# A change to a kernel

A Trainium2 kernel in raw Bass. Each change is traced through the code before it is run; then its result is given, and at the end why.

## The inputs

From the reference program:

~~~python
kernel_name = 'mk_adaln_ffn_d1_seqx_r8_1971d6'
~~~

The reference program's inputs, by name, type and shape:

~~~text
x: float32 [32, 128, 128]
fside_BxS_0: float32 [32, 128]
itok_BxSxS_0_4: int32 [32, 128, 128]
fside_BxSxS_0: float32 [32, 128, 128]
cond_2048: float32 [32, 256]
mask_BxS_ff1: float32 [32, 128]
mask_BxS_ff0: float32 [32, 128]
L0_cond_init_mem: float32 [1, 128]
L0_cond_w_qin: float32 [128, 128]
L0_cond_b_qin: float32 [128]
L0_cond_w_pl: float32 [128, 128]
L0_cond_b_pl: float32 [128]
L0_cond_w_pc: float32 [128, 128]
L0_cond_b_pc: float32 [128]
L0_cond_w_q: float32 [128, 384]
L0_cond_b_q: float32 [128]
L0_cond_w_k: float32 [128, 384]
L0_cond_b_k: float32 [128]
L0_cond_w_v: float32 [128, 384]
L0_cond_b_v: float32 [128]
L0_cond_w_pk: float32 [128, 128]
L0_cond_b_pk: float32 [128]
L0_cond_w_pv: float32 [128, 128]
L0_cond_b_pv: float32 [128]
L0_cond_w_mu: float32 [128, 256]
L0_cond_b_mu: float32 [128]
L0_cond_w_cb: float32 [128, 256]
L0_cond_b_cb: float32 [128]
L0_ffn_in_proj_w: float32 [384, 128]
L0_ffn_in_proj_b: float32 [384]
L0_ffn_out_proj_w: float32 [128, 128]
L0_ffn_out_proj_b: float32 [128]
L0_ffn_ln1_g: float32 [128]
L0_ffn_ln1_b: float32 [128]
L0_ffn_ln2_g: float32 [128]
L0_ffn_ln2_b: float32 [128]
L0_ffn_w_group: float32 [128, 4]
L0_ffn_b_group: float32 [4]
L0_ffn_w_expert: float32 [4, 128, 2]
L0_ffn_b_expert: float32 [4, 2]
L0_ffn_w1: float32 [8, 128, 256]
L0_ffn_b1: float32 [8, 256]
L0_ffn_w2: float32 [8, 256, 128]
L0_ffn_b2: float32 [8, 128]
~~~

## The kernel

This version passes the check below. Parts that the changes do not touch are left out, as marked.

~~~python
from contextlib import ExitStack
import numpy as np
import concourse.bass as bass
from concourse import mybir
F32 = mybir.dt.float32
BF16 = mybir.dt.bfloat16
I32 = mybir.dt.int32
ALU = mybir.AluOpType
ACT = mybir.ActivationFunctionType
AX_X = mybir.AxisListType.X
B, N, D = 32, 128, 128
TOK = B * N
GB = 4
G = B // GB
GT = GB * N
T_ITER = 4
TYPES = 4
ALPHA = 0.2
BIG = float(2.0 ** 53)
NPART = 3
QK = 2 * TYPES
GROUPS_E, EXPERTS, FF = 4, 8, 256
LOGITS = GROUPS_E + EXPERTS
WCOLS = {}
# ... lines 25 to 31 stand in the diff
        at += n
# ... lines 33 to 39 left out
NR = 920
HEADS = 16
HD = D // HEADS
VW = HD + 1
STRIP = 32
ROWS_R = D // STRIP
PER_R = HEADS // ROWS_R
VROW = 192
VPITCH = 176
# ... lines 49 to 56 left out
DUMMY = EXPERTS * REGION
# ... lines 58 to 68 stand in the diff
NC = _constants()
WORK = 17024
def shape_constants():
    c = np.zeros((128, NC), np.float32)
    at = {n: c[:, a:b] for n, (a, b) in CCOLS.items()}
# ... lines 74 to 80 left out
    at["half"][:] = -0.5
    at["before"][:] = np.triu(np.ones((128, 128)), 1)
# ... lines 83 to 93 stand in the diff
        def sem(name):
            return ctx.enter_context(nc.semaphore(name))
        x_t = sb("x_t", [128, TOK])
        ctx_t = sb("ctx_t", [128, TOK])
        w = sb("w", [128, NW])
        cst = sb("cst", [128, NC])
        rowv = sb("rowv", [128, NR])
# ... lines 101 to 103 left out
        room_w = sb("room_w", [128, WORK])
        penalty = room_p[:, :].bitcast(BF16).rearrange("p (b i m) -> p b i m", b=B, i=TYPES)
        pl_t = room_v[:, 0:TOK]
        adj_s = ctx_t[:, :].bitcast(I32)
# ... lines 108 to 130 left out
        mask_b = A(128, TOK)
        qkx = A(128, B, T_ITER, QK)
        w_v = A(128, 2, GB, 2, D + QK)
        ck_w2 = A(128, T_ITER * B, TYPES)
        bk_w2 = A(128, T_ITER * B * TYPES)
        key_fold = A(128, 3, T_ITER, B, TYPES)
        kbias = A(128, T_ITER, B, TYPES)
        shared = used["a"]
        w_x = A(128, B, D + TYPES + T_ITER * TYPES)
        used["a"] = shared
        plpc = A(128, 2, GT)
# ... lines 142 to 146 left out
        b2_at = used["a"]
        prob_t = A(128, GB, N)
        msg_s = A(128, GT)
        ctx_raw = A(128, GT)
# ... lines 151 to 159 left out
        ck = sb("ck", [128, T_ITER * B])
        cv = sb("cv", [128, T_ITER, B])
        bq_w1 = sb("bq_w1", [128, TYPES])
        query_fold = sb("query_fold", [128, 3, TYPES])
        qbias = sb("qbias", [128, TYPES])
# ... lines 165 to 195 left out
        id_s = sb("id_s", [128, B], I32)
# ... lines 197 to 237 left out
        t_base = sb("t_base", [128, LATER])
# ... lines 239 to 245 stand in the diff
        w1_r = Cf(128, 4, W1ROW)
# ... lines 247 to 258 left out
        ones_h = sb("ones_h", [128, 128], BF16)
# ... lines 260 to 268 stand in the diff
        def R(name):
            a, b = RCOLS[name]
            return rowv[:, a:b]
        def bank(name, shape, dt=F32):
            return ctx.enter_context(nc.psum_tensor(name, shape, dt))
        SC = bank("SC", [128, ROWS_R, GT])
        ST = bank("ST", [128, ROWS_R, GT])
        four = lambda ap: ap.rearrange("p (a n) -> p a n", a=4)
        TB = [four(SC[:, b, :]) for b in range(GB)]
        wide_v = ST[:, 0:2, :].rearrange("p r c -> p (r c)")
        V = wide_v[:, 0:GB * VPITCH].rearrange("p (a c) -> p a c", c=VPITCH)
        SEL = wide_v[:, GB * VPITCH:2 * GT].bitcast(BF16)
        PT = M = four(ST[:, 2, :])
        PC = U = ST[:, 3, :]
        M0, PT0, PC0 = four(ST[:, 0, :]), four(ST[:, 1, :]), ST[:, 2, :]
        VX = SC[:, 2:4, :].rearrange("p r (a c) -> p (r a) c", c=256)
        X0, X1 = ST[:, 0, :], ST[:, 1, :]
        OT = SC[:, 0, :]
        OQ = SC[:, 1, :]
        MT = SC[:, 2, 0:GT // 2].bitcast(BF16)
# ... lines 289 to 292 left out
        HT = [ST[:, 0, 0:FF], SC[:, 0, 0:FF]]
        YB = [ST[:, 3, 0:D], SC[:, 3, 0:D]]
# ... lines 295 to 308 stand in the diff
        (pc_done, plpc_done, wv_ready, v_done, qk_done, hi_done, res1_done, mid_done, parts_done,
         v_evac, sel_done, sel_copied, placed, t_done, red_done, top_done, shift_done, leaky_done, exp_done,
         inv_done, prob_done, pt_done, pt_evac, msg_done, msg_evac, mu_done, ctx_done) = (sem(n) for n in (
# ... lines 312 to 314 left out
             "pt_evac", "msg_done", "msg_evac", "mu_done", "ctx_done"))
        sems = {}
        def S(name):
# ... lines 318 to 324 stand in the diff
            g, b = divmod(u, GB)
# ... lines 326 to 335 left out
            return name if p < G - 2 else "last_" + name
# ... lines 337 to 347 stand in the diff
            return t + (g + k) // G, (g + k) % G
        def vx_out(copy, eng, read, pair):
            eng.wait_ge(vx_mm, pair + 1)
            bs = slice(2 * pair, 2 * pair + 2)
            vb = VX[:, 2 * (pair % 2):2 * (pair % 2) + 2, :]
            copy(vx[:, bs, :], vb[:, :, 0:D])
            copy(qkx[:, bs, :, 0:TYPES], vb[:, :, D:D + TYPES].unsqueeze(2).broadcast_to([128, 2, T_ITER, TYPES]))
            copy(qkx[:, bs, :, TYPES:QK], vb[:, :, D + TYPES:D + TYPES * (1 + T_ITER)]
                 .rearrange("p b (t i) -> p b t i", i=TYPES)).then_inc(read, 1)
        block = ctx.enter_context(nc.Block())
# ... lines 358 to 371 stand in the diff
                sp.dma_start(sorted_rows[e * REGION:(e + 1) * REGION, :].rearrange("(p r) c -> p r c", p=N),
                             pad_row.unsqueeze(1).broadcast_to([N, REGION // N, ROW])).then_inc(S("padded"), 16)
            sp.dma_start(sorted_rows[DUMMY:DUMMY + N, :], pad_row).then_inc(S("padded"), 16)
# ... lines 375 to 410 left out
        def _(pool):
            pool.memset(spread[:, :, :, :], 0.0).then_inc(S("spread_ready"), 1)
            pool.wait_ge(S("spread_ready"), 1)
            rows_of = lambda ap: ap[:, :, :, 0:NPART * QK].rearrange("p k b (n j) -> p k b n j", j=QK)
            pool.memset(rows_of(spread)[:, 0, :, :, TYPES], 1.0).then_inc(S("spread_ready"), 1)
            pool.memset(units[:, :], 1.0).then_inc(S("spread_ready"), 1)
# ... lines 417 to 426 stand in the diff
            for par in range(2):
# ... lines 428 to 449 stand in the diff
                pool.wait_ge(parts_done, s + 1)
                queries = parts[:, :, :, 0:TYPES]
                pool.tensor_tensor(rows_of(spread)[:, 0, :, :, 0:TYPES], queries,
# ... lines 453 to 464 stand in the diff
                pool.tensor_tensor(ctx_t[:, cols], ctx_raw[:, :], mask_b[:, cols], ALU.mult).then_inc(ctx_done, 1)
            def step(t, g):
                s = t * G + g
                if ahead(t, g, 5):
                    pool.wait_ge(v_done, s + 4)
# ... lines 470 to 480 stand in the diff
            for par in range(2):
                ones = v_a[:, par, :, 0:HEADS * VW].rearrange("p b (h c) -> p b h c", c=VW)[:, :, :, HD]
                pool.memset(ones, 1.0).then_inc(S("va_ones"), 1)
# ... lines 484 to 487 left out
                pool.tensor_tensor(rstd[:, :], ve[:, :], C("half"), ALU.pow).then_inc(S("rstd_ready"), 1)
# ... lines 489 to 600 left out
        def _(pe):
            flat = "p a n -> p (a n)"
            pe.wait_ge(in_w, 16)
            pe.matmul(U[:, 0:B], W("qin"), w[:, WCOLS["fside"][0]:WCOLS["fside"][1]], start=True, stop=True)\
                .then_inc(z_chain, 1)
# ... lines 606 to 652 stand in the diff
                pe.wait_ge(wv_ready, s + 1)
                if not (isinstance(s, int) and s == 0):
# ... lines 655 to 663 stand in the diff
                                   w_v[:, g % 2, b, 1, :], start=False, stop=b in (2, 3))
                mm.then_inc(v_done, 1)
            def turn_parts(s):
                pe.wait_ge(placed, 2 * s + 2)
                pe.wait_ge(v_evac, s + 1)
                if not (isinstance(s, int) and s == 0):
                    pe.wait_ge(sel_copied, s)
                for k in range(1 + TYPES):
                    mm = pe.transpose(SEL[:, k * N:(k + 1) * N], spread[:, k, :, :].rearrange("p b r -> p (b r)"),
                                      ident_h[:, :])
                mm.then_inc(sel_done, 1)
# ... lines 675 to 687 left out
            def turn(s):
                pe.wait_ge(prob_done, s + 1)
                pe.wait_ge(msg_evac, s + 1)
                for b in range(GB):
                    mm = pe.transpose(PT[:, b, :], prob[:, b, :], C("ident"))
                mm.then_inc(pt_done, 1)
            def message(s, g):
                pe.wait_ge(pt_evac, s + 1)
                pe.wait_ge(v_evac, s + 1)
                for b in range(GB):
                    mm = pe.matmul(M[:, b, :], v_s[:, g % 4, b, :], prob_t[:, b, :], start=True, stop=True)
# ... lines 699 to 735 stand in the diff
            penalties(2, 2)
# ... lines 737 to 743 stand in the diff
                update_message(s, g)
                if last_round and g == G - 4:
                    pe.wait_ge(v_evac, STEPS)
                    pe.wait_ge(qk_done, STEPS)
                    pe.wait_ge(S("u_out"), STEPS - G + 2)
                    cond(0, X0)
                if ahead(t, g, 1):
# ... lines 751 to 757 stand in the diff
                    value(0, X0)
                    pe.wait_ge(S("query_ready"), 1)
                    pe.wait_ge(S("u_out"), STEPS - G + 3)
                    cond(1, X1)
                if last_round and g == G - 2:
                    scores(0)
                if ahead(t, g, 3):
# ... lines 765 to 770 stand in the diff
                    turn_parts(s + 4)
                if last_round and g == G - 4:
                    pe.wait_ge(sel_copied, STEPS)
                    query(0, X1)
                    key(0, X0)
# ... lines 776 to 999 left out
            for k in range(SLOTS + LAST - 1):
                rest(k)
                t = k - 4
                if 0 <= t < SLOTS:
# ... lines 1004 to 1010 stand in the diff
                        pe.wait_ge(S("res_ready"), t - 1)
                    pe.matmul(YB[t % 2], ones_h[0:NPART, :], b2_h[:, bass.ds(e * D, D)], start=True, stop=False)
                    pe.wait_ge(S("ht_ready"), t + 1)
                    for f in range(2):
                        mm = pe.matmul(YB[t % 2], ht_s[:, t % 2, f * N:(f + 1) * N],
# ... lines 1016 to 1047 left out
        def _(dve):
# ... lines 1049 to 1054 left out
            dve.scalar_tensor_tensor(elu_s[:, :], elu_z[:, :], 0.0, elu_e[:, :], ALU.max, ALU.add).then_inc(z_chain, 1)
            dve.wait_ge(z_chain, 5)
# ... lines 1057 to 1131 stand in the diff
                                  qkx[:, g * GB:(g + 1) * GB, bass.ds(t, 1), :].rearrange("p b t j -> p (b t) j"),
# ... lines 1133 to 1161 left out
                dve.reciprocal(inv[:, :], total[:, :]).then_inc(inv_done, 1)
# ... lines 1163 to 1185 stand in the diff
                if ahead(t, g, 2):
# ... lines 1187 to 1198 stand in the diff
                for i in range(PER_R):
                    dve.tensor_scalar(k_m[:, 0, i, :], k_s[:, 0, :], C("hmask")[:, i:i + 1], None, ALU.mult)\
# ... lines 1201 to 1349 left out
            def rows_x(p):
                row = rows[:, p % 2, :, D:2 * D]
                dve.wait_ge(S(f"in_rows{p % 2}"), 16 * (p // 2 + 1))
# ... lines 1353 to 1359 stand in the diff
            dve.tensor_copy(ones_h[:, :], C("ones")).then_inc(S("halves_ready"), 1)
            dve.tensor_copy(base_h[:, :], C("base")).then_inc(S("halves_ready"), 1)
# ... lines 1362 to 1533 left out
        def _(act):
# ... lines 1535 to 1564 stand in the diff
                for b in range(GB):
# ... lines 1566 to 1584 left out
            def parts_turned(s):
                act.wait_ge(sel_done, s + 1)
                if not (isinstance(s, int) and s == 0):
# ... lines 1588 to 1603 stand in the diff
            parts_turned(2)
            probabilities_out(0)
            exps(1)
            message_out(0, 0, 0)
# ... lines 1608 to 1614 stand in the diff
                if last_round and g == G - 4:
                    cond_out(0, X0)
                if ahead(t, g, 1):
                    probabilities_out(s + 1)
                if ahead(t, g, 2):
                    exps(s + 2)
                if ahead(t, g, 1):
                    message_out(s + 1, *after(t, g, 1))
                if ahead(t, g, 2):
                    probabilities(s + 2)
                if last_round and g == G - 4:
                    query_out(0, X1)
                    key_out(0, X0)
                if last_round and g == G - 3:
                    cond_out(1, X1)
# ... lines 1630 to 1773 left out
    cols = np.zeros((128, 24), np.float32)
# ... lines 1775 to 1789 left out
    rowvecs = np.concatenate([f["in_proj_b"][2 * D:], f["out_proj_b"], np.zeros(LOGITS, np.float32), f["ln1_g"], f["ln1_b"], f["ln2_g"],
                              f["ln2_b"], f["b_group"], f["b_expert"].reshape(-1), c["b_v"]]).reshape(1, NR)
# ... lines 1792 to 1804 left out
~~~

## The check

Each version is built for the chip and then run in the instruction-level simulator with its race detector on. The run must end, and the outputs must be finite and agree with the reference within bounds. A version can fail by a data race, a semaphore race, a deadlock, NaN or inf, wrong values, a read of memory that it has not written, or a refusal by the build. The simulator fills memory that was never written with NaN and refuses most reads of bytes that still belong to an earlier tile. The race detector takes semaphore waits and drains, with what follows from them, as order. Queue order serves between TensorE's matmuls and transposes, except in the row-tile case below; on another engine it does not order a compute instruction's write after an earlier compute instruction's read, whatever the distance. It also counts as data races, when nothing orders them, two engines on one PSUM bank and 32-partition quadrant, reads included; two matmuls from different row tiles of one tiling mode into one bank and quadrant; and two Pool instructions in which different Q7 cores both read or both write the same 16 partitions, the cores being counted from each operand's start partition. A wait on an engine's compute instruction covers its earlier compute instructions. Most reads of SBUF or PSUM bytes last written under another tensor's name are refused, padding included.

## Change 1, to the kernel above

~~~diff
--- before.py
+++ after.py
@@ -25,7 +25,7 @@
 def _columns():
     at = 0
     for name, n in (("bias", 24), ("fside", B), ("qin", D), ("qt", T_ITER * D), ("pk", D), ("pv", D),
-                    ("w1t", TYPES), ("w2t", TYPES), ("wk", 3 * D), ("wq", 3 * D), ("v", 3 * D), ("pl", D), ("pc", D),
+                    ("w1t", TYPES), ("w2t", TYPES), ("pl", D), ("wk", 3 * D), ("wq", 3 * D), ("v", 3 * D), ("pc", D),
                     ("mu", 2 * D), ("cb", 2 * D), ("wi", 3 * D), ("wo", D), ("wog", LOGITS),
                     ("gate", LOGITS), ("wow", D)):
         WCOLS[name] = (at, at + n)
@@ -58,11 +58,12 @@
 W1ROW = FF + FF // 128
 FAR = 1 << 20
 EPS = 1e-5
+FIRST_COLS = ((0, D + TYPES), (D + TYPES, 2 * D + TYPES), (2 * D + TYPES, 3 * D + TYPES), (3 * D + TYPES, 3 * D + 2 * TYPES))
 CCOLS = {}
 def _constants():
     at = 0
     for name, n in (("ident", 128), ("gdir", LOGITS), ("ones", 128), ("hmask", PER_R), ("pref", 4), ("iota", 8), ("base", 8), ("half", 4), ("before", 128),
-                    ("start", 32), ("upto", 64), ("tile", 40), ("less", NPART - 1)):
+                    ("start", 32), ("upto", 64), ("tile", 40)):
         CCOLS[name] = (at, at + n)
         at += n
     return at
@@ -83,11 +84,10 @@
     at["start"][:] = np.arange(32) * N
     at["upto"][:] = np.tril(np.ones((8, 8))).reshape(-1)
     at["tile"][:] = np.arange(40)
-    for n in range(1, NPART):
-        at["less"][n:, n - 1] = -1.0
     return c
 def build(nc, x, xT, adj, mask, weights, rowvecs, consts, ids, w1, w2, b2, out):
     sorted_rows = nc.dram_tensor("sorted_rows", (DUMMY + N, ROW), F32, kind="Internal").ap()
+    b2_rows = nc.dram_tensor("b2_rows", (NPART, EXPERTS * D), BF16, kind="Internal").ap()
     with ExitStack() as ctx:
         def sb(name, shape, dt=F32):
             return ctx.enter_context(nc.sbuf_tensor(name, shape, dt))
@@ -239,7 +239,11 @@
         row_i = sb("row_i", [128, SLOTS], I32)
         exp_i = sb("exp_i", [128, SLOTS], I32)
         w1_s, w2_s = x_t[:, 0:EXPERTS * W1ROW], ctx_t[:, 0:EXPERTS * FF]
-        b2_s = room_w[0:NPART, b2_at:b2_at + EXPERTS * D]
+        b2_s = room_w[0:EXPERTS, b2_at:b2_at + D]
+        b2_p = room_w[0:EXPERTS, b2_at + D:b2_at + D + NPART * D // 2].bitcast(BF16).rearrange("p (n d) -> p n d", n=NPART)
+        init_m = ctx_raw[:, 0:D]
+        first = ck_w2[:, :, :].rearrange("p a i -> p (a i)")
+        v_row, key_row, mu_row, pc_col = (first[:, a:b] for a, b in FIRST_COLS)
         qt_at, wk_at = WCOLS["qt"][0], WCOLS["wk"][0]
         b2_h = w[0:NPART, qt_at:qt_at + EXPERTS * D // 2].bitcast(BF16)
         pad_row = w[:, wk_at:wk_at + ROW]
@@ -260,9 +264,9 @@
         def W(name, c=0, n=D):
             a = WCOLS[name][0] + c * D
             return w[:, a:a + n]
-        def bias(name):
+        def bias(name, n=1):
             a = WCOLS["bias"][0] + BIAS[name]
-            return w[:, a:a + 1]
+            return w[:, a:a + n]
         def C(name):
             a, b = CCOLS[name]
             return cst[:, a:b]
@@ -295,14 +299,12 @@
         HBANK = [ST[:, 0, :], SC[:, 0, :]]
         def fillers(t):
             return 3 if t < 2 else 1 if t < FIRST + 2 else 0
-        in_w, in_w2, in_x, in_adj, in_mask, in_c, in_bv = (sem(n) for n in (
-            "in_w", "in_w2", "in_x", "in_adj", "in_mask", "in_c", "in_bv"))
-        (z_chain, cmd_mm, cmd_ready, ck_mm, ck_ready,
-         cv_ready, ckw2_ready, bqw1_ready, fold_mm, fold_ready, kbias_mm,
-         kbias_ready, qbias_ready, consts_ready, wx_ready, wv_const) = (sem(n) for n in (
-             "z_chain", "cmd_mm", "cmd_ready",
-             "ck_mm", "ck_ready", "cv_ready", "ckw2_ready", "bqw1_ready", "fold_mm",
-             "fold_ready", "kbias_mm", "kbias_ready", "qbias_ready",
+        in_w, in_w2, in_x, in_x2, in_adj, in_mask, in_rest, in_c, in_bv = (sem(n) for n in (
+            "in_w", "in_w2", "in_x", "in_x2", "in_adj", "in_mask", "in_rest", "in_c", "in_bv"))
+        (z_chain, cmd_ready,          ckw2_ready, bqw1_ready, setup_mm, fold_ready,          kbias_ready, qbias_ready, consts_ready, wx_ready, wv_const) = (sem(n) for n in (
+             "z_chain", "cmd_ready",
+             "ckw2_ready", "bqw1_ready", "setup_mm",
+             "fold_ready", "kbias_ready", "qbias_ready",
              "consts_ready", "wx_ready", "wv_const"))
         pl_mm, pl_done, vx_mm, vx_act, vx_dve, pen_done = (sem(n) for n in (
             "pl_mm", "pl_done", "vx_mm", "vx_act", "vx_dve", "pen_done"))
@@ -318,7 +320,11 @@
             if name not in sems:
                 sems[name] = sem(name)
             return sems[name]
+        CMD_MM, PK_MM, PV_MM, QUERY_MM, KBIAS_MM, QBIAS_MM, FIRST_MM = 1, 2, 3, 5, 8, 9, 10
+        FOLD_MM = (4, 6, 7)
+        CK_OUT, CV_OUT = T_ITER + 1, T_ITER + 2
         STEPS = T_ITER * G
+        HALF = TOK // 2
         LEAD = 2
         FLOW = range(-LEAD, B + 1)
         def group(u, back):
@@ -337,11 +343,17 @@
         def nth(p):
             return p + 1 if p < G - 2 else p - G + 3
         def rounds(eng, step):
-            with eng.Fori(0, T_ITER - 1) as t:
+            for g in range(G):
+                step(0, g)
+            with eng.Fori(1, T_ITER - 1) as t:
                 for g in range(G):
                     step(t, g)
             for g in range(G):
                 step(T_ITER - 1, g)
+        def closing(t):
+            return isinstance(t, int) and t == T_ITER - 1
+        def opens(s):
+            return isinstance(s, int) and s < G
         def ahead(t, g, k):
             return not isinstance(t, int) or t * G + g + k < STEPS
         def after(t, g, k):
@@ -358,14 +370,20 @@
         @block.sync
         def _(sp):
             sp.dma_start(w[:, 0:NW_FIRST], weights[:, 0:NW_FIRST]).then_inc(in_w, 16)
+            sp.dma_start(x_t[:, 0:HALF], xT[:, 0:HALF]).then_inc(in_x, 16)
             sp.dma_start(cst[:, :], consts).then_inc(in_c, 16)
             sp.dma_start(w[:, NW_FIRST:NW], weights[:, NW_FIRST:NW]).then_inc(in_w2, 16)
+            sp.dma_start(x_t[:, HALF:TOK], xT[:, HALF:TOK]).then_inc(in_x2, 16)
+            sp.dma_start(mask_b[:, 0:2 * GT], mask[:, 0:2 * GT].broadcast_to([128, 2 * GT])).then_inc(in_mask, 16)
+            sp.dma_start(rowv[:, :], rowvecs.broadcast_to([128, NR])).then_inc(in_bv, 16)
             sp.dma_start(adj_s[:, :], adj).then_inc(in_adj, 16)
-            sp.dma_start(x_t[:, :], xT).then_inc(in_x, 16)
-            sp.dma_start(mask_b[:, :], mask.broadcast_to([128, TOK])).then_inc(in_mask, 16)
-            sp.dma_start(rowv[:, :], rowvecs.broadcast_to([128, NR])).then_inc(in_bv, 16)
-            sp.dma_start(b2_s, b2.broadcast_to([NPART, EXPERTS * D])).then_inc(in_bv, 16)
-            sp.dma_start(id_s[:, :], ids).then_inc(in_bv, 16)
+            sp.dma_start(mask_b[:, 2 * GT:TOK], mask[:, 2 * GT:TOK].broadcast_to([128, TOK - 2 * GT])).then_inc(in_rest, 16)
+            sp.dma_start(b2_s, b2.rearrange("o (e d) -> (o e) d", e=EXPERTS)).then_inc(in_rest, 16)
+            sp.dma_start(id_s[:, :], ids).then_inc(in_rest, 16)
+            sp.wait_ge(S("b2_parts"), 5)
+            sp.dma_start(b2_rows.rearrange("n (e d) -> e n d", e=EXPERTS), b2_p).then_inc(S("b2_moved"), 16)
+            sp.wait_ge(S("b2_moved"), 16)
+            sp.dma_start(b2_h, b2_rows).then_inc(S("b2_moved"), 16)
             sp.wait_ge(S("spread_ready"), 5 + TYPES)
             sp.wait_ge(msg_done, 1)
             for e in range(EXPERTS):
@@ -417,10 +435,9 @@
             for i in range(TYPES):
                 pool.memset(rows_of(spread)[:, 1 + i, :, :, i], 1.0).then_inc(S("spread_ready"), 1)
             pool.wait_ge(S("u_out"), 1)
-            pool.wait_ge(fold_ready, 2)
-            pool.wait_ge(msg_evac, 1)
             pool.tensor_copy(w_x[:, :, D:D + TYPES],
                              query_fold[:, 0, :].unsqueeze(1).broadcast_to([128, B, TYPES])).then_inc(wx_ready, 1)
+            pool.wait_ge(fold_ready, 1)
             for t in range(T_ITER):
                 pool.tensor_copy(w_x[:, :, D + TYPES * (1 + t):D + TYPES * (2 + t)],
                                  key_fold[:, 0, t, :, :]).then_inc(wx_ready, 1)
@@ -428,22 +445,41 @@
                 pool.tensor_copy(w_v[:, par, :, :, D:D + TYPES],
                                  query_fold[:, 1:3, :].unsqueeze(1).broadcast_to([128, GB, 2, TYPES]))\
                     .then_inc(S("wv_query"), 1)
+            pool.wait_ge(fold_ready, 2)
+            pool.wait_ge(msg_evac, 1)
             def key_columns(t, g):
                 pool.tensor_copy(w_v[:, g % 2, :, :, D + TYPES:D + QK],
                                  key_fold[:, 1:3, bass.ds(t, 1), g * GB:(g + 1) * GB, :]
                                  .rearrange("p c t b i -> p (t b) c i")).then_inc(wv_ready, 1)
             key_columns(0, 0)
             key_columns(0, 1)
-            pool.memset(pad_row, 0.0).then_inc(S("spread_ready"), 1)
-            pool.wait_ge(S("spread_ready"), 4 + TYPES)
-            pool.memset(pad_row[:, 2 * D + 1:2 * D + 2].bitcast(I32), FAR).then_inc(S("spread_ready"), 1)
-            pool.wait_ge(in_bv, 48)
-            for g in range(G):
+            def first_products(g):
+                cols = slice(g * GT, (g + 1) * GT)
+                if g < 2:
+                    pool.wait_ge(in_mask, 16)
+                    pool.wait_ge(vx_mm, 2 * g + 2)
+                else:
+                    pool.wait_ge(v_done, g - 1)
+                    pool.wait_ge(in_rest, 48)
+                pool.tensor_scalar(plpc[:, g % 2, :], mask_b[:, cols], pc_col[:, 0:1], bias("pc"), ALU.mult, ALU.add)\
+                    .then_inc(S("pc_ready"), 1)
+                pool.wait_ge(S("pc_ready"), g + 1)
+                pool.wait_ge(pl_done, g + 1)
+                pool.tensor_tensor(plpc[:, g % 2, :], plpc[:, g % 2, :], pl_t[:, cols], ALU.mult).then_inc(plpc_done, 1)
+            def add_bias(g):
                 pool.wait_ge(vx_act, g + 1)
                 pool.wait_ge(vx_dve, g + 1)
                 bs = slice(g * GB, (g + 1) * GB)
                 pool.tensor_tensor(vx[:, bs, :], vx[:, bs, :], R("bv").unsqueeze(1).broadcast_to([128, GB, D]), ALU.add)\
                     .then_inc(S("vx_ready"), 1)
+            def bias_parts():
+                pool.wait_ge(in_rest, 48)
+                pool.tensor_copy(b2_p[:, 0, :], b2_s).then_inc(S("b2_parts"), 1)
+                for n in range(1, NPART):
+                    pool.wait_ge(S("b2_parts"), 2 * n - 1)
+                    pool.tensor_tensor(b2_s, b2_s, b2_p[:, n - 1, :], ALU.subtract).then_inc(S("b2_parts"), 1)
+                    pool.wait_ge(S("b2_parts"), 2 * n)
+                    pool.tensor_copy(b2_p[:, n, :], b2_s).then_inc(S("b2_parts"), 1)
             def place(s):
                 if not (isinstance(s, int) and s == 0):
                     pool.wait_ge(sel_done, s)
@@ -453,12 +489,26 @@
                                    units[:, :].rearrange("p (b n i) -> p b n i", b=GB, n=NPART), ALU.mult)                    .then_inc(placed, 1)
                 pool.tensor_copy(rows_of(spread)[:, 1:1 + TYPES, :, :, TYPES],
                                  parts[:, :, :, TYPES:QK].rearrange("p b n i -> p i b n")).then_inc(placed, 1)
+            pool.wait_ge(S("first_ready"), 1)
+            first_products(0)
+            pool.wait_ge(in_bv, 16)
+            add_bias(0)
+            first_products(1)
             pool.wait_ge(S("spread_ready"), 3 + TYPES)
             place(0)
+            add_bias(1)
             for k in range(2, 5):
                 pool.wait_ge(v_done, k - 1)
                 key_columns(0, k)
                 place(k - 1)
+                first_products(k)
+                add_bias(k)
+                if k == 2:
+                    bias_parts()
+            pool.memset(pad_row, 0.0).then_inc(S("spread_ready"), 1)
+            pool.wait_ge(S("spread_ready"), 4 + TYPES)
+            pool.memset(pad_row[:, 2 * D + 1:2 * D + 2].bitcast(I32), FAR).then_inc(S("spread_ready"), 1)
+            pool.wait_ge(pen_done, 2 * TYPES)
             def masked_context(s, t, g):
                 pool.wait_ge(S("u_out"), s + 2)
                 cols = slice(g * GT, (g + 1) * GT)
@@ -470,11 +520,14 @@
                     key_columns(*after(t, g, 5))
                 if ahead(t, g, 4):
                     place(s + 4)
-                if not isinstance(t, int):
+                if opens(s) and opens(s + 5):
+                    first_products(s + 5)
+                    add_bias(s + 5)
+                if not closing(t):
                     pool.wait_ge(t_done, s + 4)
                     masked_context(s, t, g)
             rounds(pool, step)
-            pool.wait_ge(ctx_done, STEPS)
+            pool.wait_ge(ctx_done, STEPS - G)
             pool.memset(v_a[:, :, :, :], 0.0).then_inc(S("va_zero"), 1)
             pool.memset(nmp[:, :, :, :], 0.0).then_inc(S("va_zero"), 1)
             pool.wait_ge(S("va_zero"), 1)
@@ -606,47 +659,63 @@
             pe.wait_ge(z_chain, 6)
             for t in range(T_ITER):
                 mm = pe.matmul(M0[:, t, 0:B], W("qt", t), q_base[:, :], start=True, stop=True)
-            mm.then_inc(cmd_mm, 1)
+            mm.then_inc(setup_mm, 1)
+            def local(g):
+                if g >= 2:
+                    pe.wait_ge(pl_done, g - 1)
+                pe.wait_ge(in_x if g < G // 2 else in_x2, 16)
+                pe.matmul(TB[g % 2][:, :, :].rearrange(flat), W("pl"), x_t[:, g * GT:(g + 1) * GT],
+                          start=True, stop=True).then_inc(pl_mm, 1)
+            def x_values(g):
+                for b in range(g * GB, (g + 1) * GB):
+                    if b % 2 == 0 and b >= GB:
+                        pe.wait_ge(vx_act if b % GB == 0 else vx_dve, b // GB)
+                    mm = pe.matmul(VX[:, b % GB, 0:D + TYPES * (1 + T_ITER)], x_t[:, b * N:(b + 1) * N], w_x[:, b, :],
+                                   start=True, stop=True)
+                    if b % 2:
+                        mm.then_inc(vx_mm, 1)
+            local(0)
             pe.wait_ge(cmd_ready, T_ITER)
             cmds = cmd[:, :, :].rearrange("p t b -> p (t b)")
-            pe.matmul(PT0[:, 0, :], W("pk"), cmds, start=True, stop=True).then_inc(ck_mm, 1)
-            pe.matmul(U[:, 0:N], W("pv"), cmds, start=True, stop=True).then_inc(ck_mm, 1)
+            pe.matmul(PT0[:, 0, :], W("pk"), cmds, start=True, stop=True).then_inc(setup_mm, 1)
+            pe.matmul(U[:, 0:N], W("pv"), cmds, start=True, stop=True).then_inc(setup_mm, 1)
+            local(1)
+            folds = ck_w2[:, :, :].rearrange("p a i -> p (a i)")
+            def fold(c, bk):
+                pe.matmul(bk[:, :, :].rearrange(flat), W("wk", c), folds, start=True, stop=True).then_inc(setup_mm, 1)
             pe.wait_ge(in_w2, 16)
             pe.wait_ge(ckw2_ready, 1)
-            folds = ck_w2[:, :, :].rearrange("p a i -> p (a i)")
-            for c, bk in enumerate((TB[0], TB[1], M0)):
-                pe.matmul(bk[:, :, :].rearrange(flat), W("wk", c), folds, start=True, stop=True).then_inc(fold_mm, 1)
-            pe.wait_ge(cv_ready, 1)
+            fold(0, M0)
             for c in range(3):
-                mm = pe.matmul(U[:, TYPES * c:TYPES * (c + 1)], W("wq", c),
+                mm = pe.matmul(PC0[:, TYPES * c:TYPES * (c + 1)], W("wq", c),
                                w[:, WCOLS["w1t"][0]:WCOLS["w1t"][1]], start=True, stop=True)
-            mm.then_inc(fold_mm, 1)
-            pe.wait_ge(in_c, 16)
-            pe.wait_ge(ck_ready, 1)
-            pe.wait_ge(ckw2_ready, 2)
-            pe.matmul(PT0[:, :, :].rearrange(flat), C("ones"), bk_w2[:, :], start=True, stop=True).then_inc(kbias_mm, 1)
-            pe.wait_ge(bqw1_ready, 1)
-            pe.matmul(PC0[:, 0:TYPES], C("ones"), bq_w1[:, :], start=True, stop=True).then_inc(kbias_mm, 1)
-            pe.wait_ge(in_x, 16)
-            pe.wait_ge(fold_ready, 2)
-            for g in range(G):
-                if g >= 2:
-                    pe.wait_ge(pl_done, g - 1)
-                pe.matmul(TB[g % 2][:, :, :].rearrange(flat), W("pl"), x_t[:, g * GT:(g + 1) * GT],
-                          start=True, stop=True).then_inc(pl_mm, 1)
+            mm.then_inc(setup_mm, 1)
+            local(2)
+            fold(1, PT0)
             pe.wait_ge(wx_ready, 1 + T_ITER)
             pe.wait_ge(wv_const, 4)
-            for b in range(B):
-                if b % 2 == 0 and b >= GB:
-                    pe.wait_ge(vx_act if b % GB == 0 else vx_dve, b // GB)
-                mm = pe.matmul(VX[:, b % GB, 0:D + TYPES * (1 + T_ITER)], x_t[:, b * N:(b + 1) * N], w_x[:, b, :],
-                               start=True, stop=True)
-                if b % 2:
-                    mm.then_inc(vx_mm, 1)
+            x_values(0)
+            pe.wait_ge(fold_ready, 1)
+            fold(2, M0)
+            pe.wait_ge(in_c, 16)
+            pe.wait_ge(ckw2_ready, 2)
+            pe.wait_ge(fold_ready, 2)
+            pe.matmul(PT0[:, :, :].rearrange(flat), C("ones"), bk_w2[:, :], start=True, stop=True).then_inc(setup_mm, 1)
+            pe.wait_ge(S("u_out"), 1)
+            pe.wait_ge(bqw1_ready, 1)
+            pe.matmul(PC0[:, 0:TYPES], C("ones"), bq_w1[:, :], start=True, stop=True).then_inc(setup_mm, 1)
+            pe.wait_ge(cmd_ready, CV_OUT)
+            pe.wait_ge(S("init_ready"), 2)
+            (va, vb), (ka, kb), (ma, mb), (pa, pb) = FIRST_COLS
+            pe.matmul(U[:, va:va + D], init_m, W("v", 1), start=True, stop=True)
+            pe.matmul(U[:, va + D:vb], init_m, query_fold[:, 1, :], start=True, stop=True)
+            pe.matmul(U[:, ka:kb], init_m, key_fold[:, 1, 0, :, :].rearrange("p b i -> p (b i)"), start=True, stop=True)
+            pe.matmul(U[:, ma:mb], init_m, W("mu", 0), start=True, stop=True)
+            pe.matmul(U[:, pa:pb], W("pc"), bias("init", TYPES), start=True, stop=True).then_inc(setup_mm, 1)
+            x_values(1)
             def pc(s, g, evac):
-                pe.wait_ge(ctx_done, s + 1)
-                if not (isinstance(s, int) and s == 0):
-                    pe.wait_ge(plpc_done, s)
+                pe.wait_ge(ctx_done, s + 1 - G)
+                pe.wait_ge(plpc_done, s)
                 pe.wait_ge(S("u_out"), evac)
                 pe.matmul(PC[:, :], W("pc"), ctx_t[:, g * GT:(g + 1) * GT], start=True, stop=True).then_inc(pc_done, 1)
             def v_product(s, g):
@@ -655,9 +724,16 @@
                     pe.wait_ge(qk_done, s)
                     pe.wait_ge(v_evac, s)
                     pe.wait_ge(sel_copied, s)
-                for b in range(GB):
-                    pe.matmul(V[:, b, 0:D + QK], ctx_t[:, g * GT + b * N:g * GT + (b + 1) * N],
-                              w_v[:, g % 2, b, 0, :], start=b in (0, 3), stop=False)
+                if opens(s):
+                    for b in (0, 3, 1, 2):
+                        at, cols = slice(STRIP * (b // 3), STRIP * (b // 3 + 1)), slice(g * GT + b * N, g * GT + (b + 1) * N)
+                        keys = slice((g * GB + b) * TYPES, (g * GB + b + 1) * TYPES)
+                        pe.matmul(V[:, b, 0:D + TYPES], mask_b[at, cols], v_row[at, :], start=b in (0, 3), stop=False)
+                        pe.matmul(V[:, b, D + TYPES:D + QK], mask_b[at, cols], key_row[at, keys], start=False, stop=False)
+                else:
+                    for b in range(GB):
+                        pe.matmul(V[:, b, 0:D + QK], ctx_t[:, g * GT + b * N:g * GT + (b + 1) * N],
+                                  w_v[:, g % 2, b, 0, :], start=b in (0, 3), stop=False)
                 pe.wait_ge(plpc_done, s + 1)
                 for b in range(GB):
                     mm = pe.matmul(V[:, b, 0:D + QK], plpc[:, g % 2, b * N:(b + 1) * N],
@@ -699,37 +775,48 @@
                 mm.then_inc(msg_done, 1)
             def update_context(s, g):
                 pe.wait_ge(S("u_out"), s + 1)
-                pe.wait_ge(plpc_done, s + 5 if not isinstance(s, int) else min(s + 5, STEPS))
-                pe.matmul(U[:, :], W("mu", 0), ctx_t[:, g * GT:(g + 1) * GT], start=True, stop=False)
+                if not (opens(s) and opens(s + 4)):
+                    pe.wait_ge(plpc_done, s + 5 if not isinstance(s, int) else min(s + 5, STEPS))
+                if opens(s):
+                    pe.matmul(U[:, :], mu_row[0:STRIP, :], mask_b[0:STRIP, g * GT:(g + 1) * GT], start=True, stop=False)
+                else:
+                    pe.matmul(U[:, :], W("mu", 0), ctx_t[:, g * GT:(g + 1) * GT], start=True, stop=False)
             def update_message(s, g):
                 pe.wait_ge(msg_evac, s + 2)
                 pe.matmul(U[:, :], W("mu", 1), msg_s[:, :], start=False, stop=True).then_inc(mu_done, 1)
             pe.wait_ge(qbias_ready, 1)
             pe.wait_ge(kbias_ready, 1)
-            pc(0, 0, 1)
+            pe.wait_ge(S("first_ready"), 1)
+            pe.wait_ge(msg_evac, 1)
+            pe.wait_ge(in_mask, 16)
             pe.wait_ge(S("wv_query"), 2)
+            x_values(2)
+            v_product(0, 0)
+            x_values(3)
+            local(3)
+            pe.wait_ge(consts_ready, 1)
+            turn_parts(0)
+            x_values(4)
+            v_product(1, 1)
+            x_values(5)
+            x_values(6)
+            x_values(7)
+            for g in range(4, G):
+                local(g)
+            pe.wait_ge(pl_done, G)
             pe.wait_ge(vx_act, B // GB)
             pe.wait_ge(vx_dve, B // GB)
-            v_product(0, 0)
-            pc(1, 1, 1)
-            pe.wait_ge(consts_ready, 1)
-            turn_parts(0)
-            v_product(1, 1)
-            pc(2, 2, 1)
-            pe.wait_ge(pl_done, G)
             pe.wait_ge(pen_done, TYPES)
-            pe.wait_ge(msg_evac, 1)
             penalties(0, 0)
             score_products(0)
             turn_parts(1)
+            pe.wait_ge(in_rest, 48)
             v_product(2, 2)
-            pc(3, 3, 1)
             pe.wait_ge(red_done, 1)
             penalties(1, 1)
             score_products(1)
             turn_parts(2)
             v_product(3, 3)
-            pc(4, 4, 1)
             turn(0)
             pe.wait_ge(red_done, 2)
             message(0, 0)
@@ -737,7 +824,7 @@
             turn_parts(3)
             def step(t, g):
                 s = t * G + g
-                last_round = isinstance(t, int)
+                last_round = closing(t)
                 if ahead(t, g, 2):
                     score_products(s + 2)
                 update_context(s, g)
@@ -751,7 +838,7 @@
                     turn(s + 1)
                 if ahead(t, g, 4):
                     v_product(s + 4, (g + 4) % G)
-                if ahead(t, g, 5):
+                if ahead(t, g, 5) and not opens(s + 5):
                     pc(s + 5, (g + 5) % G, s + 2)
                 if last_round and g == G - 3:
                     pe.wait_ge(S("key_ready"), 1)
@@ -765,6 +852,8 @@
                     pe.wait_ge(red_done, s + 3)
                 if ahead(t, g, 1):
                     message(s + 1, (g + 1) % G)
+                if isinstance(s, int) and s + 3 == G // 2:
+                    pe.wait_ge(pen_done, 2 * TYPES)
                 if ahead(t, g, 3):
                     penalties(s + 3, (g + 3) % G)
                 if ahead(t, g, 4):
@@ -1004,7 +1093,7 @@
                     e = pe.value_load(exp_i[0:1, t:t + 1], min_val=0, max_val=EXPERTS - 1)
                     if t == 0:
                         pe.wait_ge(S("ex_ready"), 2 * B)
-                        pe.wait_ge(S("b2_parts"), 5)
+                        pe.wait_ge(S("b2_moved"), 32)
                     if t == 1:
                         pe.wait_ge(S("ot_ready"), B)
                     if t >= 2:
@@ -1057,75 +1146,53 @@
             dve.tensor_scalar(q_base[:, :], elu_s[:, :], -1.0, None, ALU.add).then_inc(z_chain, 1)
             dve.tensor_scalar(bq_w1[:, :], w[:, WCOLS["w1t"][0]:WCOLS["w1t"][1]], bias("q"), None, ALU.mult)\
                 .then_inc(bqw1_ready, 1)
-            def v_columns(batches):
-                dve.tensor_copy(w_x[:, batches, 0:D], W("v", 0).unsqueeze(1).broadcast_to([128, B // 2, D]))\
-                    .then_inc(wv_const, 1)
-            dve.wait_ge(in_w2, 16)
-            v_columns(slice(0, B // 2))
+            dve.memset(init_m, 0.0).then_inc(S("init_ready"), 1)
             dve.wait_ge(in_c, 16)
             dve.tensor_copy(ident_h[:, :], C("ident")).then_inc(consts_ready, 1)
-            dve.wait_ge(ck_ready, 1)
+            dve.wait_ge(S("init_ready"), 1)
+            heads = lambda ap: ap.rearrange("p (r c) -> p r c", r=ROWS_R)[:, :, 0]
+            dve.tensor_scalar(heads(init_m), heads(C("ones")), bias("init"), None, ALU.mult).then_inc(S("init_ready"), 1)
+            dve.wait_ge(cmd_ready, CK_OUT)
             dve.tensor_tensor(ck_w2[:, :, :], ck[:, :].unsqueeze(2).broadcast_to([128, T_ITER * B, TYPES]),
                               w[:, WCOLS["w2t"][0]:WCOLS["w2t"][1]].unsqueeze(1).broadcast_to([128, T_ITER * B, TYPES]),
                               ALU.mult).then_inc(ckw2_ready, 1)
             dve.wait_ge(ckw2_ready, 1)
             dve.tensor_scalar(bk_w2[:, :], ck_w2[:, :, :].rearrange("p a i -> p (a i)"), bias("k"), None, ALU.mult)\
                 .then_inc(ckw2_ready, 1)
-            v_columns(slice(B // 2, B))
+            dve.wait_ge(in_w2, 16)
+            dve.tensor_copy(w_x[:, B // 2:B, 0:D], W("v", 0).unsqueeze(1).broadcast_to([128, B // 2, D])).then_inc(wv_const, 1)
             for par in range(2):
                 dve.tensor_copy(w_v[:, par, :, :, 0:D],
                                 W("v", 1, 2 * D).rearrange("p (c d) -> p c d", c=2).unsqueeze(1)
                                 .broadcast_to([128, GB, 2, D])).then_inc(wv_const, 1)
-            dve.wait_ge(in_adj, 16)
-            adjs = adj_s[:, :].rearrange("p (b m) -> p b m", b=B)
-            for i in range(TYPES):
-                dve.tensor_scalar(penalty[:, :, i, :], adjs, float(i + 1), -BIG, ALU.not_equal, ALU.mult)\
-                    .then_inc(pen_done, 1)
-                if i == 1:
-                    dve.wait_ge(kbias_mm, 1)
-                    dve.tensor_copy(kbias[:, :, :, :].rearrange("p t b i -> p (t b i)"),
-                                    PT0[:, :, :].rearrange("p a n -> p (a n)")).then_inc(kbias_ready, 1)
-                    dve.wait_ge(kbias_mm, 2)
-                    dve.tensor_copy(qbias[:, :], PC0[:, 0:TYPES]).then_inc(qbias_ready, 1)
-            dve.wait_ge(in_mask, 16)
-            dve.wait_ge(pen_done, TYPES)
-            dve.tensor_scalar(ctx_t[:, :], mask_b[:, :], bias("init"), None, ALU.mult).then_inc(ctx_done, G)
-            def bias_parts(n):
-                less = C("less")[0:NPART, :]
-                dve.wait_ge(in_bv, 48)
-                if n:
-                    dve.wait_ge(S("b2_parts"), n)
-                if n == 0:
-                    op = dve.tensor_copy(b2_h, b2_s)
-                elif n == 2:
-                    op = dve.tensor_copy(b2_h, b2_s)
-                elif n == 1:
-                    op = dve.scalar_tensor_tensor(b2_s, b2_h, less[:, 0:1], b2_s, ALU.mult, ALU.add)
-                elif n == 3:
-                    op = dve.scalar_tensor_tensor(b2_s, b2_h, less[:, 1:2], b2_s, ALU.mult, ALU.add)
-                else:
-                    op = dve.tensor_copy(b2_h, b2_s)
-                op.then_inc(S("b2_parts"), 1)
-            for pair in range(1, B // 2, 2):
-                vx_out(dve.tensor_copy, dve, vx_dve, pair)
-                if pair // 2 < 5:
-                    bias_parts(pair // 2)
+            def x_values_out(g):
+                vx_out(dve.tensor_copy, dve, vx_dve, 2 * g + 1)
+            def penalties_of(half, i):
+                bs = slice(half * B // 2, (half + 1) * B // 2)
+                dve.wait_ge(in_adj, 16)
+                dve.tensor_scalar(penalty[:, bs, i, :], adj_s[:, half * HALF:(half + 1) * HALF].rearrange("p (b m) -> p b m", m=N),
+                                  float(i + 1), -BIG, ALU.not_equal, ALU.mult).then_inc(pen_done, 1)
+            def biases():
+                dve.wait_ge(setup_mm, KBIAS_MM)
+                dve.tensor_copy(kbias[:, :, :, :].rearrange("p t b i -> p (t b i)"),
+                                PT0[:, :, :].rearrange("p a n -> p (a n)")).then_inc(kbias_ready, 1)
+                dve.wait_ge(setup_mm, QBIAS_MM)
+                dve.tensor_copy(qbias[:, :], PC0[:, 0:TYPES]).then_inc(qbias_ready, 1)
+            def query_key_bias(ga, gb):
+                dve.wait_ge(vx_act, gb)
+                dve.wait_ge(vx_dve, gb)
+                dve.wait_ge(qbias_ready, 1)
+                dve.wait_ge(kbias_ready, 1)
+                bs = slice(ga * GB, gb * GB)
+                dve.tensor_tensor(qkx[:, bs, :, 0:TYPES], qkx[:, bs, :, 0:TYPES],
+                                  qbias[:, :].unsqueeze(1).unsqueeze(1).broadcast_to([128, (gb - ga) * GB, T_ITER, TYPES]),
+                                  ALU.add).then_inc(S("qkx_ready"), 1)
+                dve.tensor_tensor(qkx[:, bs, :, TYPES:QK], qkx[:, bs, :, TYPES:QK],
+                                  kbias[:, :, bs, :].rearrange("p t b i -> p b t i"), ALU.add).then_inc(S("qkx_ready"), 1)
             def pl_times_pc(s, g):
-                dve.wait_ge(pc_done, s + 1)
+                dve.wait_ge(pc_done, s + 1 - G)
                 dve.scalar_tensor_tensor(plpc[:, g % 2, :], PC[:, :], bias("pc"), pl_t[:, g * GT:(g + 1) * GT],
                                          ALU.add, ALU.mult).then_inc(plpc_done, 1)
-            dve.wait_ge(pl_done, G)
-            pl_times_pc(0, 0)
-            dve.wait_ge(vx_act, B // GB)
-            dve.wait_ge(vx_dve, B // GB)
-            dve.wait_ge(qbias_ready, 1)
-            dve.wait_ge(kbias_ready, 1)
-            dve.tensor_tensor(qkx[:, :, :, 0:TYPES], qkx[:, :, :, 0:TYPES],
-                              qbias[:, :].unsqueeze(1).unsqueeze(1).broadcast_to([128, B, T_ITER, TYPES]), ALU.add)\
-                .then_inc(S("qkx_ready"), 1)
-            dve.tensor_tensor(qkx[:, :, :, TYPES:QK], qkx[:, :, :, TYPES:QK],
-                              kbias[:, :, :, :].rearrange("p t b i -> p b t i"), ALU.add).then_inc(S("qkx_ready"), 1)
-            dve.wait_ge(S("qkx_ready"), 2)
             def score_columns(s, t, g):
                 dve.wait_ge(v_done, s + 1)
                 dve.tensor_tensor(qk[:, :, :], V[:, :, D:D + QK],
@@ -1163,23 +1230,42 @@
             def columns(s, t, g):
                 score_columns(s, t, g)
                 score_parts(s)
+            x_values_out(0)
+            biases()
+            x_values_out(1)
+            query_key_bias(0, 2)
+            dve.wait_ge(S("qkx_ready"), 2)
+            x_values_out(2)
+            penalties_of(0, 0)
             columns(0, 0, 0)
-            dve.wait_ge(S("vx_ready"), G)
+            x_values_out(3)
+            dve.wait_ge(S("vx_ready"), 1)
             v_out(0, 0)
-            pl_times_pc(1, 1)
+            penalties_of(0, 1)
+            x_values_out(4)
+            query_key_bias(2, 4)
             columns(1, 0, 1)
+            x_values_out(5)
+            dve.wait_ge(S("vx_ready"), 2)
             v_out(1, 1)
-            pl_times_pc(2, 2)
+            x_values_out(6)
+            penalties_of(0, 2)
+            x_values_out(7)
+            penalties_of(0, 3)
+            query_key_bias(4, G)
+            dve.wait_ge(S("qkx_ready"), 6)
             scores_out(0)
             columns(2, 0, 2)
+            dve.wait_ge(S("vx_ready"), 3)
             v_out(2, 2)
-            pl_times_pc(3, 3)
             inverse(0)
+            penalties_of(1, 0)
             scores_out(1)
             columns(3, 0, 3)
+            dve.wait_ge(S("vx_ready"), 4)
             v_out(3, 3)
-            pl_times_pc(4, 4)
             inverse(1)
+            penalties_of(1, 1)
             def step(t, g):
                 s = t * G + g
                 tn, n = after(t, g, 4)
@@ -1187,12 +1273,17 @@
                     scores_out(s + 2)
                 if ahead(t, g, 4):
                     columns(s + 4, tn, n)
+                    if opens(s + 4):
+                        dve.wait_ge(S("vx_ready"), s + 5)
                     v_out(s + 4, n)
-                if isinstance(t, int) and g == G - 3:
+                if closing(t) and g == G - 3:
                     first_keys()
                 if ahead(t, g, 2):
                     inverse(s + 2)
-                if ahead(t, g, 5):
+                if isinstance(s, int) and s == 0:
+                    penalties_of(1, 2)
+                    penalties_of(1, 3)
+                if ahead(t, g, 5) and not opens(s + 5):
                     pl_times_pc(s + 5, (g + 5) % G)
             def first_keys():
                 dve.wait_ge(S("key_ready"), 1)
@@ -1353,7 +1444,7 @@
                 dve.tensor_tensor(row, row, R("ln2b").unsqueeze(1).broadcast_to([128, GB, D]), ALU.add)\
                     .then_inc(S(early(p, "row_x")), 1)
             rounds(dve, step)
-            dve.wait_ge(in_bv, 48)
+            dve.wait_ge(in_bv, 16)
             value_out(0, X0)
             first_queries()
             dve.tensor_copy(before_h[:, :], C("before")).then_inc(S("halves_ready"), 1)
@@ -1535,30 +1626,45 @@
             act.wait_ge(z_chain, 3)
             act.activation(elu_e[:, :], elu_n[:, :], ACT.Exp).then_inc(z_chain, 1)
             act.wait_ge(in_w, 16)
-            act.wait_ge(cmd_mm, 1)
+            act.wait_ge(setup_mm, CMD_MM)
             for t in range(T_ITER):
                 act.activation(cmd[:, t, :], M0[:, t, 0:B], ACT.Identity, bias=bias(f"qt{t}")).then_inc(cmd_ready, 1)
-            act.wait_ge(ck_mm, 1)
-            act.activation(ck[:, :], PT0[:, 0, :], ACT.Identity, bias=bias("pk")).then_inc(ck_ready, 1)
-            act.wait_ge(ck_mm, 2)
+            act.wait_ge(setup_mm, PK_MM)
+            act.activation(ck[:, :], PT0[:, 0, :], ACT.Identity, bias=bias("pk")).then_inc(cmd_ready, 1)
+            act.wait_ge(setup_mm, PV_MM)
             act.activation(cv[:, :, :].rearrange("p t b -> p (t b)"), U[:, 0:N], ACT.Identity, bias=bias("pv"))\
-                .then_inc(cv_ready, 1)
-            for c, bk in enumerate((TB[0], TB[1], M0)):
-                act.wait_ge(fold_mm, c + 1)
-                act.activation(key_fold[:, c, :, :, :].rearrange("p t b i -> p (t b i)"),
-                               bk[:, :, :].rearrange("p a n -> p (a n)"), ACT.Copy)\
-                    .then_inc(fold_ready if c < 2 else msg_evac, 1)
-            act.wait_ge(fold_mm, 4)
-            act.activation(query_fold[:, :, :].rearrange("p c i -> p (c i)"), U[:, 0:3 * TYPES], ACT.Copy)\
-                .then_inc(S("u_out"), 1)
-            for g in range(G):
+                .then_inc(cmd_ready, 1)
+            def local_out(g):
                 act.wait_ge(pl_mm, g + 1)
                 act.activation(pl_t[:, g * GT:(g + 1) * GT], TB[g % 2][:, :, :].rearrange("p a n -> p (a n)"),
                                ACT.Identity, bias=bias("pl")).then_inc(pl_done, 1)
-            for pair in range(0, B // 2, 2):
-                vx_out(act.copy, act, vx_act, pair)
+            def fold_out(c, bk, at, done):
+                act.wait_ge(setup_mm, at)
+                act.activation(key_fold[:, c, :, :, :].rearrange("p t b i -> p (t b i)"),
+                               bk[:, :, :].rearrange("p a n -> p (a n)"), ACT.Copy).then_inc(done, 1)
+            def x_values_out(g):
+                vx_out(act.copy, act, vx_act, 2 * g)
+            local_out(0)
+            act.wait_ge(in_w2, 16)
+            act.copy(w_x[:, 0:B // 2, 0:D], W("v", 0).unsqueeze(1).broadcast_to([128, B // 2, D])).then_inc(wv_const, 1)
+            fold_out(0, M0, FOLD_MM[0], fold_ready)
+            local_out(1)
+            act.wait_ge(setup_mm, QUERY_MM)
+            act.activation(query_fold[:, :, :].rearrange("p c i -> p (c i)"), PC0[:, 0:3 * TYPES], ACT.Copy)\
+                .then_inc(S("u_out"), 1)
+            local_out(2)
+            fold_out(1, PT0, FOLD_MM[1], fold_ready)
+            x_values_out(0)
+            fold_out(2, M0, FOLD_MM[2], msg_evac)
+            act.wait_ge(setup_mm, FIRST_MM)
+            act.copy(first[:, 0:FIRST_COLS[-1][1]], U[:, 0:FIRST_COLS[-1][1]]).then_inc(S("first_ready"), 1)
+            for g in range(1, 4):
+                x_values_out(g)
+            local_out(3)
             def probabilities_out(s):
                 act.wait_ge(pt_done, s + 1)
+                if isinstance(s, int) and s == 0:
+                    act.wait_ge(S("b2_moved"), 16)
                 act.activation(prob_t[:, :, :], PT[:, :, :], ACT.Copy).then_inc(pt_evac, 1)
             def message_out(s, t, g):
                 act.wait_ge(msg_done, s + 1)
@@ -1588,16 +1694,21 @@
                     act.wait_ge(t_done, s)
                 act.activation(turned[:, :, :].rearrange("p k m -> p (k m)"), SEL, ACT.Copy).then_inc(sel_copied, 1)
             def context(s, t, g):
-                if isinstance(t, int) and t == T_ITER - 1:
+                if closing(t):
                     act.wait_ge(mu_done, s + 1)
                     act.activation(ctx_t[:, g * GT:(g + 1) * GT], U[:, :], ACT.Identity, bias=bias("mu"))\
                         .then_inc(S("u_out"), 1)
                 else:
-                    act.wait_ge(ctx_done, G + s)
+                    if not (isinstance(s, int) and s == 0):
+                        act.wait_ge(ctx_done, s)
                     act.wait_ge(mu_done, s + 1)
                     act.activation(ctx_raw[:, :], U[:, :], ACT.Identity, bias=bias("mu")).then_inc(S("u_out"), 1)
-            act.wait_ge(cv_ready, 1)
+            act.wait_ge(cmd_ready, CV_OUT)
             parts_turned(0)
+            for g in range(4, G):
+                x_values_out(g)
+            for g in range(4, G):
+                local_out(g)
             parts_turned(1)
             exps(0)
             probabilities(0)
@@ -1608,7 +1719,7 @@
             probabilities(1)
             def step(t, g):
                 s = t * G + g
-                last_round = isinstance(t, int)
+                last_round = closing(t)
                 if ahead(t, g, 3):
                     parts_turned(s + 3)
                 context(s, t, g)
~~~

### Trace

1. The diff, hunk by hunk.
 - `_columns`: "pl" moves ahead of "wk", so the first weight DMA may carry it.
 - `FIRST_COLS` is added; the "less" constants go; DRAM `b2_rows` is added.
 - `b2_s`, `b2_p` and `init_m` become views of room_w; `first` is a view of `ck_w2`.
 - `bias(name, n)` widens. Semaphores are renamed: `setup_mm` counts 1..10, `cmd_ready` 1..6, and `in_x2` and `in_rest` are new.
 - `rounds` unrolls round 0; `closing` replaces the last-round isinstance tests, and `opens` is added.
 - sp: xT and the mask are split in two, and b2 goes through DRAM.
 - Pool: `first_products`, `add_bias` and `bias_parts`, interleaved with `place`.
 - PE: `local`, `x_values` and `fold` interleaved; rank-one products with `mask_b` in round 0.
 - DVE: `penalties_of` halves, `biases`, `query_key_bias`. ACT: the outputs are reordered.

2. Setup counts. setup_mm: commands 1, pk 2, pv 3, fold(0) 4, query 5, fold(1) 6, fold(2) 7, key bias 8, query bias 9, FIRST 10. These equal the constants. cmd_ready: 4 commands, ck 5, cv 6, equal to `CK_OUT` and `CV_OUT`. No miscount.

3. PSUM in setup. M0 (ST 0) takes fold(0) after `cmd_ready` 4 and fold(2) after `fold_ready` 1. PT0 takes fold(1) after `ckw2_ready` 1, which follows ck's evacuation, and the key bias after `fold_ready` 2. PC0 takes the query bias after `u_out` 1. U takes FIRST after `cmd_ready` 6. Every reuse has a wait.

4. Rank-one start. `heads(init_m)` sets columns 0, 32, 64 and 96, so `v_row` has its value in rows 0, 32, 64 and 96 and zeros elsewhere. `mask_b[at, cols]` times `v_row[at, :]` contracts 32 rows to mask times init·W, the old context product. Are two row tiles in one bank? b = 0, 1, 2 use rows 0:32 and columns 0..487 of bank 0; b = 3 uses rows 32:64 and columns 528..663, bank 1. Different banks, and `start=b in (0, 3)` is first in each.

5. `first` overwrites `ck_w2` after setup_mm 10. The three folds are earlier, and DVE's read of it is behind `ckw2_ready` 2, which PE awaited. Its slices end at 392 of 512 columns. Closed.

6. w_x shares columns with plpc: 148 per batch. plpc half 0 is columns 0..511, batches 0..3; `vx_mm` 2 covers them. Half 1 is 512..1023, batches 3..6; `vx_mm` 4 covers batches 0..7. Later buffers over w_x stand in lines left out. The old b2 load to `b2_at` ran with no wait beside w_x, which puts `b2_at`, and so ctx_raw, outside w_x.

7. b2: `b2_parts` reaches 5 (copy, subtract, copy, subtract, copy), each link awaited. ACT writes prob_t only after `b2_moved` 16; PE reads `b2_h` after 32; sp waits for 16 between the DMAs. Only the first DMA can meet 16.

8. Cycles at the start. PE's x_values(1) needs vx_act 1 and vx_dve 1; both engines drain group 0 first. v_product(0) needs plpc_done 1; Pool reaches it after FIRST. turn_parts(0) needs v_evac 1, which follows DVE's x_values_out(3), whose matmuls PE issued earlier. x_values(5) needs vx_act 5, after parts_turned(0). Then pen_done 4 comes after x_values_out(7). Pool's wait for pen_done 8 is met by DVE in step 0; that needs vx_ready 5, from add_bias(4) before the wait. No cycle shows.

9. Penalties. `pen_done` 4 means batches 0..15, which groups 0..3 use. Group 4 is penalized in step s = 1, where `s + 3 == G // 2` brings the wait for 8. Pool writes ctx_t, which held adj, only after 8. Closed.

10. The split of x_t. sp writes `x_t[:, HALF:TOK]` with `then_inc(in_x2, 16)`; HALF is 2048, batch 16. Who awaits it before a read? The only wait is in `local`: `pe.wait_ge(in_x if g < G // 2 else in_x2, 16)`, so only for g = 4..7. `x_values(g)` reads `x_t[:, b * N:(b + 1) * N]` and waits only on vx_act and vx_dve.

11. PE's order by hand: local(0), local(1), local(2), x_values(0) to x_values(3), local(3) (on in_x), turn_parts(0), `x_values(4)`, v_product(1, 1), x_values(5), (6), (7), and only then `for g in range(4, G): local(g)`. x_values(4) has b = 16..19, columns 2048..2559, in the second half. So the reads of b = 16..31 precede the first wait on in_x2. Before the change one wait on in_x covered the whole of x_t.

12. Does anything close it indirectly? in_x2 is a new name, so unchanged left-out lines cannot wait on it, and no other changed line does. PE awaits in_mask, whose DMA is issued later on the same queue. The Trainium skill's DMA page says completion is not FIFO per issuing engine and that only the full count means all data landed. So in_mask says nothing about the xT half. in_x, in_w2 and in_c are different DMAs as well.

13. Remaining places. qkx: columns(1) uses batches 4..7, biased in the first call and awaited by `qkx_ready` 2; columns(2) follows 6. spread_ready reaches 9 as sp expects. mask_b's second part is behind in_rest on Pool and PE. These hold.

14. Weighing. The one unclosed access is x_values(4..7) reading the second half of x_t with no order after its DMA. The data would usually have landed by then, so NaN is less likely than the race detector's report. The forecast is a data race in SBUF between the sp DMA and the PE matmul; the doubt is whether the detector orders DMAs of one queue.

Verdict before the run: it fails with a data race (chance of passing: 17 in 100).

### Result

The version passed the check. It also gave the right result on a Trainium2 chip.

## Why change 1 passed

A near version failed with a data race:

~~~text
PsumBankConflict: PSUM bank conflict (core 0): PE WRITE(ST) and the earlier PE WRITE(ST) both use PSUM bank 4, partitions 0-31, and nothing orders them: the earlier instruction is PE instruction #36 and engine PE is only synchronized with PE instructions through #31. PSUM collision: two Tensor Engine matmuls from different row tiles (stationary operands at SBUF partitions 0 and 32, tiling mode 32x128) write the same PSUM bank quadrant (partitions 0-127 and 0-127) without ordering. The PE array runs different row tiles of one tiling mode concurrently; on trn2 this is NRT error 1004 (PSUM_COLLISION) at 4 or more fp32 columns per matmul and silently wrong sums at 1-2 columns.
[cut]
~~~

From that version to this one:

~~~diff
--- before.py
+++ after.py
@@ -726,10 +726,8 @@
                     pe.wait_ge(sel_copied, s)
                 if opens(s):
-                    for b in range(GB):
-                        at, cols = slice(STRIP * b, STRIP * (b + 1)), slice(g * GT + b * N, g * GT + (b + 1) * N)
+                    for b in (0, 3, 1, 2):
+                        at, cols = slice(STRIP * (b // 3), STRIP * (b // 3 + 1)), slice(g * GT + b * N, g * GT + (b + 1) * N)
+                        keys = slice((g * GB + b) * TYPES, (g * GB + b + 1) * TYPES)
                         pe.matmul(V[:, b, 0:D + TYPES], mask_b[at, cols], v_row[at, :], start=b in (0, 3), stop=False)
-                    for b in range(GB):
-                        at, cols = slice(STRIP * b, STRIP * (b + 1)), slice(g * GT + b * N, g * GT + (b + 1) * N)
-                        keys = slice((g * GB + b) * TYPES, (g * GB + b + 1) * TYPES)
                         pe.matmul(V[:, b, D + TYPES:D + QK], mask_b[at, cols], key_row[at, keys], start=False, stop=False)
                 else:
@@ -781,8 +779,5 @@
                     pe.wait_ge(plpc_done, s + 5 if not isinstance(s, int) else min(s + 5, STEPS))
                 if opens(s):
-                    for b in range(GB):
-                        at = slice(STRIP * b, STRIP * (b + 1))
-                        pe.matmul(U[:, b * N:(b + 1) * N], mu_row[at, :], mask_b[at, g * GT + b * N:g * GT + (b + 1) * N],
-                                  start=b == 0, stop=False)
+                    pe.matmul(U[:, :], mu_row[0:STRIP, :], mask_b[0:STRIP, g * GT:(g + 1) * GT], start=True, stop=False)
                 else:
                     pe.matmul(U[:, :], W("mu", 0), ctx_t[:, g * GT:(g + 1) * GT], start=True, stop=False)
~~~

The place that could most easily break is round 0's row-tiled product. V's batches 0, 1 and 2 lie in columns 0 to 487 of one PSUM bank, batch 3 in columns 528 to 663, the next bank. `for b in (0, 3, 1, 2)` with `STRIP * (b // 3)` puts the first three on row tile 0 and only batch 3 on row tile 32, so no bank gets two row tiles.

The near version used `STRIP * b`. Its message names PE writes to ST, bank 4, from row tiles 0 and 32: likely batches 0 and 1 of V, since ST follows SC's four banks. The rule is in the message and the PSUM page: different row tiles of one tiling mode must not write one bank and quadrant unordered. The near version's `U` loop had the same pattern; one matmul on `mu_row[0:STRIP, :]` replaces it.

The early reads of x_t's second half also hold. PE runs `pe.wait_ge(in_mask, 16)` before `x_values(2)`, and sp issues that mask DMA after the x_t half. Both have 128 as slowest dimension, hence 16 engines by the DMA page; each engine's strongly ordered increment lands after its earlier writes. The detector likely accepts this.

The trace in hindsight. Step 12 went wrong: "in_mask says nothing about the xT half". It took the DMA page's warning, whose example is a later DMA on one engine after an earlier one on 16, as covering every pair. It did not count engines: `x_t[:, HALF:TOK]` and the broadcast `mask_b[:, 0:2 * GT]` both span 128 partitions, so each uses all 16, and the page makes each increment land after every earlier write of that engine. The full count on in_mask therefore implies the x_t half has landed. Step 14's finding falls with it; step 10 is right that `in_x2` itself is awaited only in `local`.

Step 4 did find and close the near version's fault for V, but no step examined `update_context`, where `mu_row[0:STRIP, :]` keeps U on one row tile. Step 6 placed `b2_at` outside w_x from the old load having no wait, which is an inference and not a line.

To carry over. When a DMA is split and a reader waits only on a later DMA of the same issuing engine, count the SDMA engines of both before calling it a race.
